# A change to a kernel

A Trainium2 kernel in Tile for eight cores. Each change is traced through the code before it is run; then its result is given, and at the end why.

## The inputs

From the reference program:

~~~python
kernel_name = 'mk_adj_preln_d1_adj_768_d8fa71'
_drawn_inputs = setup_float32
def setup_float32(seed: int = 0):
    np.random.seed(seed)
    _w = jnp.asarray
    def _rec_inputs():
        import jax
        import jax.numpy as jnp
        _gk = jax.random.key(0)
        x = -0.0004039 + 1 * jax.random.normal(jax.random.fold_in(_gk, 1), (128, 64, 768), jnp.float32)
        _w = (1.0 + jnp.arange(64, dtype=jnp.float32)) ** -0.5
        _w = _w / _w.mean()
        _pij = jnp.clip(0.125 * _w[:, None] * _w[None, :], 0.0, 1.0)
        _a = jax.random.uniform(jax.random.fold_in(_gk, 2), (128, 64, 64)) < _pij
        _af = _a.astype(jnp.float32)
        adj = _af
        return x, adj
    x, adj = _rec_inputs()
    def _L0_gnn_setup():
        import jax, jax.numpy as jnp
        import numpy as np
        B, S, H, L = (32, 512, 768, 2)
        def _layer_norm(z, a, b, eps=0.001):
            mu = jnp.mean(z, axis=-1, keepdims=True)
            sigma = jnp.std(z, axis=-1, keepdims=True, ddof=1)
            return (z - mu) / (sigma + eps) * a + b
        key = jax.random.key(0)
        ks = jax.random.split(key, 6)
        hidden_state = jax.random.normal(ks[0], (B, S, H), dtype=jnp.float32)
        adjacency_matrix = (jax.random.uniform(ks[1], (B, S, S)) < 0.2).astype(jnp.float32)
        W_left = 0.05 * jax.random.normal(ks[2], (L, H, H), dtype=jnp.float32)
        W_right = 0.05 * jax.random.normal(ks[3], (L, H, H), dtype=jnp.float32)
        W_lin = 0.05 * jax.random.normal(ks[4], (L, H, H), dtype=jnp.float32)
        b_lin = jnp.zeros((L, H), dtype=jnp.float32)
        ln_a = jnp.ones((L, H), dtype=jnp.float32)
        ln_b = jnp.zeros((L, H), dtype=jnp.float32)
        return {'hidden_state': hidden_state, 'adjacency_matrix': adjacency_matrix, 'W_left': W_left, 'W_right': W_right, 'W_lin': W_lin, 'b_lin': b_lin, 'ln_a': ln_a, 'ln_b': ln_b}
    _L0_gnn_all = _L0_gnn_setup()
    _L0_gnn_in = {k: v for k, v in _L0_gnn_all.items() if k in ('W_left', 'W_right', 'W_lin', 'b_lin', 'ln_a', 'ln_b', )}
    del _L0_gnn_all
    return {
        "x": x,
        "adj": adj,
        "L0_gnn_W_left": _L0_gnn_in["W_left"],
        "L0_gnn_W_right": _L0_gnn_in["W_right"],
        "L0_gnn_W_lin": _L0_gnn_in["W_lin"],
        "L0_gnn_b_lin": _L0_gnn_in["b_lin"],
        "L0_gnn_ln_a": _L0_gnn_in["ln_a"],
        "L0_gnn_ln_b": _L0_gnn_in["ln_b"],
    }
def setup_float32(seed=0):
    import zlib
    import numpy as np
    out = dict(_drawn_inputs(seed))
    spreads = {'L0_gnn_b_lin': (0.0, 0.1), 'L0_gnn_ln_a': (1.0, 0.2), 'L0_gnn_ln_b': (0.0, 0.1)}
    factors = {}
    for name, (base, spread) in spreads.items():
        noise = np.random.default_rng([zlib.crc32(name.encode()), seed]).standard_normal(out[name].shape)
        drawn = base * np.exp(spread * noise) if base else spread * noise
        out[name] = jnp.asarray(drawn.astype(out[name].dtype))
    for name, factor in factors.items():
        out[name] = (out[name] * factor).astype(out[name].dtype)
    return out
def setup_inputs():
    return {k: jnp.asarray(v).astype(jnp.bfloat16) for k, v in setup_float32(0).items()}
~~~

## The kernel

This version passes the check below.

~~~python
import math
from contextlib import ExitStack
import concourse.tile as tile
from concourse import bass, mybir
from concourse.libnrt import PhysicalAddress, logical_to_physical_core_id
from concourse.masks import make_identity
from concourse.kernels.custom_comms.operand import get_peer_info
FP32 = mybir.dt.float32
BF16 = mybir.dt.bfloat16
ACT = mybir.ActivationFunctionType
ALU = mybir.AluOpType
ENG = mybir.EngineType
P = 128
H = 768
HH = H // 2
C = H // P
S = 64
NT = 8
NARMS = 512
def input_shard_spec():
    return {
        "x": (("core_a", "core_b", "hbm"), None, None),
        "adj": (("core_a", "core_b", "hbm"), None, None),
    }
def _core(arm, rank):
    base = arm.logical - arm.logical % 8
    phys = logical_to_physical_core_id(base + rank, arm.node_id_4, trn_type="TRN2")
    return PhysicalAddress.from_phys(phys, node_id=arm.node_id_4)
def kernel(tc, ins, outs):
    nc = tc.nc
    W_l, W_r, W_n = ins["L0_gnn_W_left"], ins["L0_gnn_W_right"], ins["L0_gnn_W_lin"]
    b_lin, ln_a, ln_b = ins["L0_gnn_b_lin"], ins["L0_gnn_ln_a"], ins["L0_gnn_ln_b"]
    xf = ins["x"].rearrange("g s h -> (g s) h")
    adj = ins["adj"]
    outf = outs[0].rearrange("g s h -> (g s) h")
    inv_t = 1.0 / math.sqrt(H)
    with ExitStack() as es, ExitStack() as l0:
        def pool(name, bufs, stack=es, **k):
            return stack.enter_context(tc.tile_pool(name=name, bufs=bufs, **k))
        const = pool("const", 1)
        wpool = pool("w", 1)
        acts = pool("acts", 1)
        npool = pool("n", 2)
        work = pool("work", 2)
        opool = pool("o", 3)
        tailp = pool("tail", 1)
        small = pool("small", 8)
        spool = pool("sc", 2)
        ps_big = pool("psbig", 3, space=bass.MemoryType.PSUM)
        ps_sc = pool("pssc", 2, space=bass.MemoryType.PSUM)
        w0 = pool("w0", 1, l0)
        z0 = pool("z0", 3, l0)
        xt = [acts.tile([P, H], BF16, name=f"x{t}") for t in range(NT)]
        hlt_ = [acts.tile([P, H + 2], BF16, name=f"hl{i}") for i in range(4)]
        bx = [acts.tile([P, H], BF16, name=f"bx{t}") for t in range(NT)]
        h0 = [w0.tile([P, C, P], BF16, name=f"h0_{t}") for t in range(NT)]
        h1 = [acts.tile([P, C, P], BF16, name=f"h1_{t}") for t in range(NT)]
        wl = [w0.tile([P, C, H], BF16, name="wl0"), wpool.tile([P, C, H], BF16, name="wl1")]
        wr = [w0.tile([P, C, H], BF16, name="wr0"), wpool.tile([P, C, H], BF16, name="wr1")]
        wT = [w0.tile([P, C, H], BF16, name="wT0"), wpool.tile([P, C, H], BF16, name="wT1")]
        def tr_tile():
            return ps_big.tile([P, 16, P], BF16, name="big")
        def load_x(t):
            nc.sync.dma_start(out=xt[t][:], in_=xf[t * P : (t + 1) * P, :])
        def load_w(w, src, l, cs=range(C)):
            for c in cs:
                nc.sync.dma_start(out=w[:, c, :], in_=src[l, c * P : (c + 1) * P, :])
        ident = const.tile([P, P], BF16, name="ident")
        make_identity(nc, ident[:])
        ones = const.tile([1, P], BF16, name="ones")
        nc.vector.memset(ones[:], 1.0)
        wsrc = const.tile([P, 512], BF16, name="wsrc")
        nc.vector.memset(wsrc[:], 0.0)
        mhalf = const.tile([P, 1], FP32, name="mhalf")
        phalf = const.tile([P, 1], FP32, name="phalf")
        nc.vector.memset(mhalf[:], -0.5)
        nc.vector.memset(phalf[:], 0.5)
        a1 = const.tile([P, H], BF16, name="a1")
        b1 = const.tile([P, H], BF16, name="b1")
        adj_n = const.tile([P, NT, S], BF16, name="adj_n")
        adj_c = const.tile([P, NT // 2, 2, S], BF16, name="adj_c")
        blin = [const.tile([P, H], BF16, name=f"blin{l}") for l in range(2)]
        ab = [w0.tile([P, H], BF16, name=f"ab{i}") for i in range(2)]
        load_x(0)
        for k in range(2):
            nc.sync.dma_start_transpose(
                out=wT[0][:, :, k * HH : (k + 1) * HH], in_=W_n[0, k * HH : (k + 1) * HH, :]
            )
            if k == 0:
                load_x(1)
        load_w(wl[0], W_l, 0, range(4))
        nc.sync.dma_start(out=blin[0][:], in_=b_lin[0, :].partition_broadcast(P))
        load_w(wl[0], W_l, 0, range(4, C))
        load_x(2)
        load_x(3)
        load_w(wr[0], W_r, 0)
        nc.sync.dma_start(out=adj_n[:], in_=adj.rearrange("(t g) i j -> (g i) t j", g=2))
        for u in range(2):
            for g in range(2):
                nc.sync.dma_start(
                    out=adj_c[u * S : (u + 1) * S, :, g, :],
                    in_=adj.rearrange("(v u g) i j -> u g i v j", u=2, g=2)[u, g],
                )
        nc.sync.dma_start(out=ab[0][:], in_=ln_a[0, :].partition_broadcast(P))
        nc.sync.dma_start(out=ab[1][:], in_=ln_b[0, :].partition_broadcast(P))
        for t in range(4, NT):
            load_x(t)
        nc.sync.dma_start(out=a1[:], in_=ln_a[1, :].partition_broadcast(P))
        nc.sync.dma_start(out=b1[:], in_=ln_b[1, :].partition_broadcast(P))
        nc.sync.dma_start(out=blin[1][:], in_=b_lin[1, :].partition_broadcast(P))
        pT = [const.tile([P, P], BF16, name=f"pT{i}") for i in range(4)]
        for p in pT:
            nc.gpsimd.memset(p[:], 0.0)
        for q in hlt_:
            nc.gpsimd.memset(q[:, H : H + 1], 1.0)
        mLR = const.tile([P, NT, 2, S], BF16, name="mLR")
        adjT = const.tile([P, NT, S], BF16, name="adjT")
        def prep_masks():
            tp = ps_sc.tile([P, 4, P], BF16, name="sc")
            for v in range(NT // 2):
                nc.tensor.transpose(tp[:, v, :], adj_c[:, v].rearrange("p g j -> p (g j)"), ident[:])
            nc.vector.tensor_copy(adjT[:], tp[:, :4].rearrange("p v (u i) -> p (v u) i", u=2))
            for g in range(2):
                rows = slice(g * S, (g + 1) * S)
                nc.gpsimd.affine_select(
                    out=mLR[rows, :, 0, :], in_=adjT[rows], pattern=[[0, NT], [-1, S]], compare_op=ALU.is_ge,
                    fill=0.0, base=0, channel_multiplier=1,
                )
                nc.gpsimd.affine_select(
                    out=mLR[rows, :, 1, :], in_=adj_n[rows], pattern=[[0, NT], [1, S]], compare_op=ALU.is_gt,
                    fill=0.0, base=0, channel_multiplier=-1,
                )
        def stats(src):
            st = small.tile([P, 2, 6], FP32, name="st")
            mv = small.tile([P, 2], FP32, name="mv")
            for k in range(2):
                nc.vector.bn_stats(st[:, k, :], src[:, k * HH : (k + 1) * HH])
            nc.vector.bn_aggr(mv[:], st[:])
            return mv
        xs = {}
        def x_stats(t):
            mv = stats(xt[t][:])
            ve = small.tile([P, 1], FP32, name="ve")
            nc.vector.tensor_scalar(ve[:], mv[:, 1:2], 1e-5, None, op0=ALU.add)
            rs = small.tile([P, 1], FP32, name="rs")
            nc.gpsimd.tensor_tensor(rs[:], ve[:], mhalf[:], op=ALU.pow)
            xs[t] = (mv, rs)
        def x_z(t):
            mv, rs = xs[t]
            z = z0.tile([P, H], BF16, name="zx")
            nc.vector.tensor_scalar(z[:], xt[t][:], mv[:, 0:1], rs[:], op0=ALU.subtract, op1=ALU.mult)
            xs[t] = z
        def x_tr(t):
            tp = tr_tile()
            for c in range(C):
                nc.tensor.transpose(tp[:, c, :], xs[t][:, c * P : (c + 1) * P], ident[:])
            nc.scalar.activation(h0[t][:], tp[:, :C], ACT.Relu)
        def x_bias(t):
            mv, rs = xs[t]
            nm = small.tile([P, 1], FP32, name="nmx")
            nc.vector.tensor_scalar(nm[:], mv[:, 0:1], rs[:], -1.0, op0=ALU.mult, op1=ALU.mult)
            xs[t] = (nm, rs)
        def x_dma(t):
            nm, rs = xs[t]
            zr = z0.tile([P, H], BF16, name="zr")
            nc.scalar.activation(zr[:], xt[t][:], ACT.Relu, bias=nm[:], scale=rs[:])
            nc.sync.dma_start_transpose(out=h0[t][:], in_=zr[:])
        def halves(ap):
            return ap.rearrange("p (k f) -> p k f", k=2)
        def proj(w, h, dst, ks=(0, 1), ps=None):
            if ps is None:
                ps = ps_big.tile([P, 2, 512], FP32, name="big")
            for hc in range(ks[0] * 3, ks[-1] * 3 + 3):
                o = ps[:, hc // 3, (hc % 3) * P : (hc % 3 + 1) * P]
                for oc in range(C):
                    nc.tensor.matmul(
                        o, lhsT=w[:, oc, hc * P : (hc + 1) * P], rhs=h[:, oc, :],
                        start=(oc == 0), stop=(oc == C - 1),
                    )
            if 1 in ks:
                nc.scalar.copy(halves(dst.rearrange("p c n -> p (c n)")), ps[:, :, :HH])
            return ps
        lps = {}
        def LIh(l, t, k):
            last = l == 1 and t == NT - 1
            if k == 0 or last:
                lps[l, t] = ps_big.tile([P, 2, 512], FP32, name="big")
            ps = lps[l, t]
            h = hsrc[l][t]
            for kc in range(C):
                nc.tensor.matmul(
                    ps[:, k, :HH], lhsT=h[:, kc, :], rhs=wT[l][:, kc, k * HH : (k + 1) * HH],
                    start=(kc == 0), stop=(kc == C - 1 and not last),
                )
            if last:
                nc.tensor.matmul(
                    ps[:, k, :HH], lhsT=ones[:], rhs=blin[l][0:1, k * HH : (k + 1) * HH], start=False, stop=True
                )
            if last:
                q = hlt_[t % 4]
                ks = slice(k * HH, (k + 1) * HH)
                nc.scalar.copy(q[:, ks], ps[:, k, :HH])
                hls[l, t] = q
            elif k == 1:
                q = hlt_[t % 4]
                nc.vector.tensor_tensor(halves(q[:, :H]), ps[:, :, :HH], halves(blin[l][:]), op=ALU.add)
                hls[l, t] = q
        def scores(hs, nns, t0, fill=None):
            n = len(hs)
            ps = ps_sc.tile([P, 2, P], FP32, name="sc")
            for i in range(n):
                for kc in range(C):
                    for g in range(2):
                        r = slice(g * S, (g + 1) * S)
                        nc.tensor.matmul(
                            ps[r, i, :], lhsT=hs[i][:, kc, r], rhs=nns[i][:, :, kc, r],
                            start=(kc == 0), stop=(kc == C - 1),
                        )
            pv = ps[:, :n, :].rearrange("p i (d s) -> p i d s", d=2)
            tb = spool.tile([P, 2, 2, S], FP32, name="tb")
            ta = spool.tile([P, 2, S], FP32, name="ta")
            te = spool.tile([P, 2, S], FP32, name="te")
            ts = slice(t0, t0 + n)
            nc.vector.tensor_tensor(tb[:, :n], pv, mLR[:, ts], op=ALU.mult)
            nc.vector.tensor_tensor(ta[:, :n], tb[:, :n, 0, :], tb[:, :n, 1, :], op=ALU.add)
            nc.scalar.activation(te[:, :n], ta[:, :n], ACT.Exp, scale=inv_t)
            if fill is not None:
                fill()
            for i in range(n):
                for g in range(2):
                    r = slice(g * S, (g + 1) * S)
                    nc.vector.tensor_tensor(pT[(t0 + i) % 4][r, r], te[r, i, :], adjT[r, t0 + i, :], op=ALU.mult)
        def attend(t, hlt):
            ps = ps_big.tile([P, 2, 512], FP32, name="big")
            p = pT[t % 4]
            nc.tensor.matmul(ps[:, 1, : HH + 1], lhsT=p[:], rhs=hlt[:, HH : H + 1], start=True, stop=True)
            nc.tensor.matmul(ps[:, 0, :HH], lhsT=p[:], rhs=hlt[:, :HH], start=True, stop=True)
            r = small.tile([P, 1], FP32, name="r")
            nc.vector.tensor_scalar(r[:], ps[:, 1, HH : HH + 1], 1e-10, None, op0=ALU.add)
            nc.vector.reciprocal(r[:], r[:])
            c = work.tile([P, H], BF16, name="c")
            nc.scalar.activation(halves(c[:]), ps[:, :, :HH], ACT.Identity, scale=r[:])
            return c
        def c_stats(c):
            mv = stats(c[:])
            sd = small.tile([P, 1], FP32, name="sd")
            nc.gpsimd.tensor_tensor(sd[:], mv[:, 1:2], phalf[:], op=ALU.pow)
            return mv, sd
        def inv_den(sd):
            ri = small.tile([P, 1], FP32, name="ri")
            nc.vector.tensor_scalar(ri[:], sd[:], math.sqrt(H / (H - 1.0)), 1e-3, op0=ALU.mult, op1=ALU.add)
            nc.vector.reciprocal(ri[:], ri[:])
            return ri
        zq = {}
        hls = {}
        nn = {}
        hsrc = [h0, h1]
        def LI(l, t):
            LIh(l, t, 0)
            LIh(l, t, 1)
        def NL(l, t):
            nn[l, t] = npool.tile([P, 2, C, P], BF16, name=f"nn{t % 2}")
            proj(wl[l], hsrc[l][t], nn[l, t][:, 0])
        def NLa(l, t):
            nn[l, t] = npool.tile([P, 2, C, P], BF16, name=f"nn{t % 2}")
            return proj(wl[l], hsrc[l][t], nn[l, t][:, 0], (0,))
        def NLb(l, t, ps):
            proj(wl[l], hsrc[l][t], nn[l, t][:, 0], (1,), ps)
        def NR(l, t):
            proj(wr[l], hsrc[l][t], nn[l, t][:, 1])
        def NRh(l, t, k, ps=None):
            return proj(wr[l], hsrc[l][t], nn[l, t][:, 1], (k,), ps)
        def SC(l, *g, fill=None):
            scores([hsrc[l][t] for t in g], [nn[l, t] for t in g], g[0], fill)
        def CT0(*g):
            cs = [attend(t, hls[0, t]) for t in g]
            st = [c_stats(c) for c in cs]
            t1s = []
            for t, c, (mv, sd) in zip(g, cs, st):
                t1 = z0.tile([P, H], BF16, name="t0")
                nc.vector.scalar_tensor_tensor(
                    t1[:], c[:], mv[:, 0:1], ab[0][:], op0=ALU.subtract, op1=ALU.mult
                )
                t1s.append(t1)
            for t, t1, (mv, sd) in zip(g, t1s, st):
                ri = inv_den(sd)
                z = z0.tile([P, H], BF16, name="z")
                nc.vector.scalar_tensor_tensor(z[:], t1[:], ri[:], ab[1][:], op0=ALU.mult, op1=ALU.add)
                zq[t] = z
        def h_tr(t):
            zr = z0.tile([P, H], BF16, name="zr")
            nc.scalar.activation(zr[:], zq[t][:], ACT.Relu)
            nc.sync.dma_start_transpose(out=h1[t][:], in_=zr[:])
        def add_bx(t):
            nc.gpsimd.tensor_tensor(bx[t][:], xt[t][:], b1[:], op=ALU.add)
        def warm(n):
            ps = ps_sc.tile([P, 512], FP32, name="sc")
            for i in range(n):
                nc.tensor.matmul(ps[:], lhsT=ident[:], rhs=wsrc[:], start=True, stop=True)
        with tc.manual_schedule(engines={ENG.PE, ENG.DVE, ENG.Activation, ENG.Pool}):
            x_stats(0)
            x_z(0)
            warm(9)
            x_tr(0)
            warm(2)
            x_stats(1)
            LIh(0, 0, 0)
            x_z(1)
            x_tr(1)
            LIh(0, 0, 1)
            nc.sync.dma_start_transpose(out=wT[1][:], in_=W_n[1, :, :])
            load_w(wl[1], W_l, 1)
            load_w(wr[1], W_r, 1)
            x_stats(2)
            LI(0, 1)
            x_z(2)
            x_stats(3)
            NL(0, 0)
            x_z(3)
            x_tr(2)
            NL(0, 1)
            LI(0, 2)
            prep_masks()
            x_tr(3)
            NR(0, 0)
            x_stats(4)
            x_bias(4)
            x_stats(5)
            x_bias(5)
            NR(0, 1)
            x_dma(4)
            x_dma(5)
            LI(0, 3)
            SC(0, 0, 1)
            for a, b, e, f in ((0, 1, 2, 3), (2, 3, 4, 5), (4, 5, 6, 7)):
                if a == 2:
                    LIh(0, e, 1)
                elif a == 4:
                    LI(0, e)
                NL(0, e)
                CT0(a, b)
                NL(0, f)
                if a == 2:
                    x_dma(6)
                NR(0, e)
                if a == 2:
                    x_dma(7)
                NR(0, f)
                if a > 0:
                    h_tr(a - 2)
                    LI(0, f)
                else:
                    LIh(0, 4, 0)
                SC(0, e, f)
                if a == 0:
                    for t in (6, 7):
                        x_stats(t)
                        x_bias(t)
                else:
                    h_tr(b - 2)
                for t in (a, b):
                    add_bx(t)
            LI(1, 0)
            NL(1, 0)
            CT0(6, 7)
            add_bx(6)
            add_bx(7)
            NL(1, 1)
            h_tr(4)
            NR(1, 0)
            h_tr(5)
            NR(1, 1)
            h_tr(6)
            LI(1, 1)
            h_tr(7)
            l0.close()
            recv = pool("recv", 1).tile([P, NT, 7, H], BF16, name="recv")
            with tc.collective(replica_groups=[list(range(8))], shared_outs=[recv[:]], sems=NT + 4) as cc:
                def exchange(t, parts, sems, nrow):
                    rows = [slice(g * P // nrow, (g + 1) * P // nrow) for g in range(nrow)]
                    pieces = [(o, cs, rs) for o, cs in parts for rs in rows]
                    for arm in tc.SwitchCoreId([ENG.Pool, ENG.SP], n=NARMS):
                        rank = arm.logical % 8
                        if rank == 0:
                            if t == 0:
                                cc.wait_entry_barrier(synchronizes=[])
                            total = sum(
                                get_peer_info(_core(arm, r), arm.pa).peer_dma_mask.bit_count() for r in range(1, 8)
                            )
                            for o, cs in parts:
                                nc.sync.dma_start(out=outf[t * P : (t + 1) * P, cs], in_=o[:])
                            for sem, (o, cs, rs) in zip(sems, pieces):
                                cc.wait_inc(cc.sems[sem], total, acquire=[recv[rs, t, :, cs]])
                                nc.sync.dma_start(
                                    out=outf[NT * P :, cs].rearrange("(r t p) h -> t p r h", r=7, p=P)[t, rs],
                                    in_=recv[rs, t, :, cs],
                                )
                        else:
                            dst = _core(arm, 0)
                            for sem, (o, cs, rs) in zip(sems, pieces):
                                cc.remote_dma(
                                    recv[rs, t, rank - 1, cs], o[rs, :], remote_sem=cc.sems[sem],
                                    pid=dst.pnc, routing_id=dst.rid,
                                    dma_engine_mask=get_peer_info(arm.pa, dst).peer_dma_mask,
                                )
                def send(t, o):
                    if t < 6:
                        exchange(t, [(o, slice(0, H))], [t], 1)
                    else:
                        exchange(t, [(o, slice(0, H))], [6, 7], 2)
                def emit(t, o, v):
                    nc.vector.tensor_tensor(o[:], v[:], xt[t][:], op=ALU.max)
                    send(t, o)
                def CTa(*g):
                    cs = [attend(t, hls[1, t]) for t in g]
                    return [(t, c, *c_stats(c)) for t, c in zip(g, cs)]
                def scale1(t, c, mv, sd):
                    t1 = work.tile([P, H], BF16, name="t1")
                    nc.vector.scalar_tensor_tensor(
                        t1[:], c[:], mv[:, 0:1], a1[:], op0=ALU.subtract, op1=ALU.mult
                    )
                    return t1
                def finish1v(t, t1, sd, ri=None):
                    if ri is None:
                        ri = inv_den(sd)
                    v = work.tile([P, H], BF16, name="v")
                    nc.vector.scalar_tensor_tensor(v[:], t1[:], ri[:], bx[t][:], op0=ALU.mult, op1=ALU.add)
                    return v
                def finish1(t, t1, sd):
                    emit(t, opool.tile([P, H], BF16, name="o"), finish1v(t, t1, sd))
                def put(t, v):
                    emit(t, opool.tile([P, H], BF16, name="o"), v)
                def CTv(t):
                    ((_, c, mv, sd),) = CTa(t)
                    return finish1v(t, scale1(t, c, mv, sd), sd)
                def CT1(*g):
                    for t, c, mv, sd in CTa(*g):
                        finish1(t, scale1(t, c, mv, sd), sd)
                def CTlast(t, mid):
                    ps = [ps_big.tile([P, 2, 512], FP32, name="big") for k in range(2)]
                    p = pT[t % 4]
                    q = hls[1, t]
                    nc.tensor.matmul(ps[0][:, 1, 0:1], lhsT=p[:], rhs=q[:, H : H + 1], start=True, stop=True)
                    nc.tensor.matmul(ps[0][:, 0, :HH], lhsT=p[:], rhs=q[:, :HH], start=True, stop=True)
                    nc.tensor.matmul(ps[1][:, 0, :HH], lhsT=p[:], rhs=q[:, HH:H], start=True, stop=True)
                    r = small.tile([P, 1], FP32, name="r")
                    nc.vector.tensor_scalar(r[:], ps[0][:, 1, 0:1], 1e-10, None, op0=ALU.add)
                    nc.vector.reciprocal(r[:], r[:])
                    mid()
                    c = [tailp.tile([P, HH], BF16, name=f"c_{k}") for k in range(2)]
                    st = small.tile([P, 2, 6], FP32, name="st")
                    mv = small.tile([P, 2], FP32, name="mv")
                    nc.scalar.activation(c[0][:], ps[0][:, 0, :HH], ACT.Identity, scale=r[:])
                    nc.scalar.activation(c[1][:], ps[1][:, 0, :HH], ACT.Identity, scale=r[:])
                    for k in range(2):
                        nc.vector.bn_stats(st[:, k, :], c[k][:])
                    nc.vector.bn_aggr(mv[:], st[:])
                    sd = small.tile([P, 1], FP32, name="sd")
                    nc.gpsimd.tensor_tensor(sd[:], mv[:, 1:2], phalf[:], op=ALU.pow)
                    t1 = [tailp.tile([P, HH], BF16, name=f"t1_{k}") for k in range(2)]
                    cols = [slice(k * HH, (k + 1) * HH) for k in range(2)]
                    for k in range(2):
                        nc.vector.scalar_tensor_tensor(
                            t1[k][:], c[k][:], mv[:, 0:1], a1[:, cols[k]], op0=ALU.subtract, op1=ALU.mult
                        )
                    ri = inv_den(sd)
                    v = [tailp.tile([P, HH], BF16, name=f"v_{k}") for k in range(2)]
                    o = [tailp.tile([P, HH], BF16, name=f"o_{k}") for k in range(2)]
                    nc.scalar.activation(t1[1][:], t1[1][:], ACT.Identity, scale=ri[:])
                    nc.vector.scalar_tensor_tensor(
                        v[0][:], t1[0][:], ri[:], bx[t][:, cols[0]], op0=ALU.mult, op1=ALU.add
                    )
                    nc.vector.tensor_tensor(o[0][:], v[0][:], xt[t][:, cols[0]], op=ALU.max)
                    nc.vector.tensor_tensor(v[1][:], t1[1][:], bx[t][:, cols[1]], op=ALU.add)
                    nc.vector.tensor_tensor(o[1][:], v[1][:], xt[t][:, cols[1]], op=ALU.max)
                    exchange(t, list(zip(o, cols)), range(8, 12), 2)
                SC(1, 0, 1)
                LI(1, 2)
                NL(1, 2)
                CT1(0, 1)
                NL(1, 3)
                NR(1, 2)
                NR(1, 3)
                LI(1, 3)
                SC(1, 2, 3)
                LI(1, 4)
                NL(1, 4)
                p2, p3 = CTa(2, 3)
                finish1(2, scale1(*p2), p2[3])
                t3 = scale1(*p3)
                NR(1, 4)
                LIh(1, 5, 0)
                v3 = []
                SC(1, 4, fill=lambda: v3.append(finish1v(3, t3, p3[3])))
                put(3, v3[0])
                LIh(1, 5, 1)
                NL(1, 5)
                v4 = CTv(4)
                NR(1, 5)
                LIh(1, 6, 0)
                SC(1, 5, fill=lambda: put(4, v4))
                LIh(1, 6, 1)
                NL(1, 6)
                v5 = CTv(5)
                NR(1, 6)
                pl = NLa(1, 7)
                SC(1, 6, fill=lambda: put(5, v5))
                NLb(1, 7, pl)
                pr = NRh(1, 7, 0)
                (p6,) = CTa(6)
                t6 = scale1(*p6)
                NRh(1, 7, 1, pr)
                LIh(1, 7, 0)
                r6 = []
                SC(1, 7, fill=lambda: r6.append(inv_den(p6[3])))
                LIh(1, 7, 1)
                v6 = finish1v(6, t6, None, r6[0])
                CTlast(7, lambda: put(6, v6))
~~~

## The check

Each version is built for the chip and then run in the instruction-level simulator with its race detector on. The run must end, and the outputs must be finite and agree with the reference within bounds. A version can fail by a data race, a semaphore race, a deadlock, NaN or inf, wrong values, a read of memory that it has not written, or a refusal by the build. The simulator fills memory that was never written with NaN and refuses most reads of bytes that still belong to an earlier tile. Tile gives a tile its slot at its first write; tiles of one tag take their slots in the order in which the code first writes them, while other ready work may be reordered; a deadlock over slots is found when the kernel is built.

## Change 1, to the kernel above

~~~diff
--- before.py
+++ after.py
@@ -50,6 +50,7 @@
         ps_sc = pool("pssc", 2, space=bass.MemoryType.PSUM)
         w0 = pool("w0", 1, l0)
         z0 = pool("z0", 3, l0)
+        zz = pool("zz", 4, l0)
         xt = [acts.tile([P, H], BF16, name=f"x{t}") for t in range(NT)]
         hlt_ = [acts.tile([P, H + 2], BF16, name=f"hl{i}") for i in range(4)]
         bx = [acts.tile([P, H], BF16, name=f"bx{t}") for t in range(NT)]
@@ -90,8 +91,8 @@
                 load_x(1)
         load_w(wl[0], W_l, 0, range(4))
         nc.sync.dma_start(out=blin[0][:], in_=b_lin[0, :].partition_broadcast(P))
+        load_x(2)
         load_w(wl[0], W_l, 0, range(4, C))
-        load_x(2)
         load_x(3)
         load_w(wr[0], W_r, 0)
         nc.sync.dma_start(out=adj_n[:], in_=adj.rearrange("(t g) i j -> (g i) t j", g=2))
@@ -284,7 +285,7 @@
                 t1s.append(t1)
             for t, t1, (mv, sd) in zip(g, t1s, st):
                 ri = inv_den(sd)
-                z = z0.tile([P, H], BF16, name="z")
+                z = zz.tile([P, H], BF16, name="z")
                 nc.vector.scalar_tensor_tensor(z[:], t1[:], ri[:], ab[1][:], op0=ALU.mult, op1=ALU.add)
                 zq[t] = z
         def h_tr(t):
@@ -339,13 +340,16 @@
                     LI(0, e)
                 NL(0, e)
                 CT0(a, b)
+                if a == 2:
+                    x_stats(7)
+                    x_bias(7)
                 NL(0, f)
                 if a == 2:
                     x_dma(6)
                 NR(0, e)
+                NR(0, f)
                 if a == 2:
                     x_dma(7)
-                NR(0, f)
                 if a > 0:
                     h_tr(a - 2)
                     LI(0, f)
@@ -353,9 +357,8 @@
                     LIh(0, 4, 0)
                 SC(0, e, f)
                 if a == 0:
-                    for t in (6, 7):
-                        x_stats(t)
-                        x_bias(t)
+                    x_stats(6)
+                    x_bias(6)
                 else:
                     h_tr(b - 2)
                 for t in (a, b):
@@ -486,14 +489,13 @@
                 LI(1, 4)
                 NL(1, 4)
                 p2, p3 = CTa(2, 3)
-                finish1(2, scale1(*p2), p2[3])
-                t3 = scale1(*p3)
+                v2 = finish1v(2, scale1(*p2), p2[3])
                 NR(1, 4)
                 LIh(1, 5, 0)
-                v3 = []
-                SC(1, 4, fill=lambda: v3.append(finish1v(3, t3, p3[3])))
-                put(3, v3[0])
+                SC(1, 4, fill=lambda: put(2, v2))
                 LIh(1, 5, 1)
+                v3 = finish1v(3, scale1(*p3), p3[3])
+                put(3, v3)
                 NL(1, 5)
                 v4 = CTv(4)
                 NR(1, 5)
@@ -501,18 +503,35 @@
                 SC(1, 5, fill=lambda: put(4, v4))
                 LIh(1, 6, 1)
                 NL(1, 6)
-                v5 = CTv(5)
+                (p5,) = CTa(5)
+                t5 = scale1(*p5)
                 NR(1, 6)
                 pl = NLa(1, 7)
-                SC(1, 6, fill=lambda: put(5, v5))
+                r5 = []
+                SC(1, 6, fill=lambda: r5.append(inv_den(p5[3])))
                 NLb(1, 7, pl)
-                pr = NRh(1, 7, 0)
-                (p6,) = CTa(6)
-                t6 = scale1(*p6)
-                NRh(1, 7, 1, pr)
+                v5 = finish1v(5, t5, None, r5[0])
+                c6 = attend(6, hls[1, 6])
+                put(5, v5)
+                mv6, sd6 = c_stats(c6)
+                t6 = scale1(6, c6, mv6, sd6)
+                NR(1, 7)
                 LIh(1, 7, 0)
+                v6 = [tailp.tile([P, HH], BF16, name=f"w{k}") for k in range(2)]
+                o6 = [tailp.tile([P, HH], BF16, name=f"q{k}") for k in range(2)]
+                cols6 = [slice(k * HH, (k + 1) * HH) for k in range(2)]
                 r6 = []
-                SC(1, 7, fill=lambda: r6.append(inv_den(p6[3])))
+                def half6(k):
+                    if k == 0:
+                        r6.append(inv_den(sd6))
+                    nc.vector.scalar_tensor_tensor(
+                        v6[k][:], t6[:, cols6[k]], r6[0][:], bx[6][:, cols6[k]], op0=ALU.mult, op1=ALU.add
+                    )
+                    if k == 1:
+                        nc.vector.tensor_tensor(o6[1][:], v6[1][:], xt[6][:, cols6[1]], op=ALU.max)
+                SC(1, 7, fill=lambda: half6(0))
+                nc.vector.tensor_tensor(o6[0][:], v6[0][:], xt[6][:, cols6[0]], op=ALU.max)
                 LIh(1, 7, 1)
-                v6 = finish1v(6, t6, None, r6[0])
-                CTlast(7, lambda: put(6, v6))
+                half6(1)
+                exchange(6, list(zip(o6, cols6)), [6, 7], 1)
+                CTlast(7, lambda: None)
~~~

### Trace

1. Hunks in order.
 - A pool `zz` (4 slots) is opened on `l0`.
 - `load_x(2)` moves ahead of the last two `wl[0]` loads.
 - Tile `z` in `CT0` goes from `z0` (3 slots) to `zz`.
 - `x_stats(7)`/`x_bias(7)` move from the end of trip a=0 to after `CT0(2, 3)`. `x_dma(7)` moves behind `NR(0, f)`. Only tile 6 keeps its statistics at a=0.
 - Layer 1: tile 2's output moves into the fill of `SC(1, 4)`, and tile 3 is finished after `LIh(1, 5, 1)`. Tile 5 is split into `t5`, `r5`, `v5`, and `attend(6)` precedes `put(5, v5)`. `NR(1, 7)` is whole again.
 - Tile 6 is finished in column halves in new `tailp` tags `w0`, `w1`, `q0`, `q1`. It is sent by `exchange(6, list(zip(o6, cols6)), [6, 7], 1)`, and `mid` becomes empty.

2. Does SBUF still hold everything? The peak has `recv` open after `l0.close()`. Bytes per partition, with small tiles rounded up to 32:
 - const: ident 256, ones 256, wsrc 1024, the two halves 64, a1 and b1 3072, adj_n 1024, adj_c 1024, blin 3072, pT 1024, mLR 2048, adjT 1024; total 13888.
 - wpool: 3 x 9216 = 27648.
 - acts: x 12288, hl 4 x 1568 = 6272, bx 12288, h1 12288; total 43136.
 - npool: 2 tags x 2 x 3072 = 12288. work: 3 x 2 x 1536 = 9216. opool: 4608.
 - tailp: 8 x 768 = 6144 plus 4 x 768 = 3072; total 9216.
 - small: 8 x (64 + 7 x 32) = 2304. spool: 2 x (1024 + 512 + 512) = 4096.
 - The sum is 126400. `recv` is 8 x 7 x 768 x 2 = 86016, giving 212416.
 The Trainium skill's SBUF page gives about 208 KiB usable after the descriptor scratch, which is 212992. That leaves 576 bytes. It fits by this count, but an unseen builder reserve above 576 bytes would refuse it. The earlier `l0` phase has w0 43008, z0 3 x 4608 = 13824 and zz 6144, together 62976, which is smaller than `recv`.

3. Can `z` block? `CT0(0, 1)` takes slots 0 and 1; `CT0(2, 3)` takes 2 and 3. `h_tr(0)` and `h_tr(1)` read the first two at a=2. `CT0(4, 5)` at a=4 therefore reuses slots whose reader was issued earlier. `h_tr(2)` and `h_tr(3)` follow, then `CT0(6, 7)` takes slots 2 and 3. No ring forms.

4. Are tile 7's statistics there in time? At a=2, `x_stats(7)` sets `xs[7] = (mv, rs)`, `x_bias(7)` makes it `(nm, rs)`, and `x_dma(7)` comes later in the same trip. `x_dma(6)` reads `xs[6]` set at the end of a=0. `rs` has eight tiles in eight slots, one per t, so none is recycled. `h0[7]` is first read at a=4 by `NL(0, f)` with f=7. The `zr` order 4, 5, 6, 7, 0, 1 over three slots waits only on transposes already issued. `load_x(2)` writes `xt[2]` well before `x_stats(2)`, whatever its SP place.

5. Tiles 2 and 3 of layer 1: `c` has two slots, c2 and c3. c2 is read by `scale1(*p2)`, c3 by `scale1(*p3)` after `LIh(1, 5, 1)`. The next `c` is from `CTv(4)`, which follows both. `v2` is read in the fill and `v3` at once, so `v4` finds v2 read. `p3` keeps its `mv` and `sd`; between `CTa(2, 3)` and the use no other `mv` or `sd` is made, against 8 slots.
 Is `pT` overwritten early? `SC(1, 4)` writes `pT[0]`, last read by `attend(0)`; `SC(1, 5)` writes `pT[1]`, read by `attend(1)`; `SC(1, 6)` and `SC(1, 7)` write entries read in `CTa(2, 3)`. All of those reads stand earlier.

6. PSUM tag `big`, three slots of two banks. From `CTa(5)` the first writes run: A5, NR6, pl, A6, NR7, L7 half 0, L7 half 1, and the two of `CTlast`.
 - A6 needs A5's slot, freed by the `c5` activation on ScalarE, earlier in program order.
 - NR7 takes NR6's, freed by its copy. L7 half 0 takes pl's, freed by the copy in `NLb`, issued before `attend(6)`.
 - L7 half 1 takes A6's, freed by the c6 activation. `CTlast` takes NR7's and that of L7 half 0, whose copies are issued.
 Every evacuation precedes its successor in the code, so the ordered queues cannot cycle. `attend(6)` needs `pT[2]` from `SC(1, 6)` and `hls[1, 6]` from `LIh(1, 6, 1)`; both come first.

7. Names and operands of tile 5: `(p5,) = CTa(5)` is `(5, c, mv, sd)`, so `p5[3]` is sd. `finish1v(5, t5, None, r5[0])` skips `inv_den`. The fill runs inside `scores` before `r5[0]` is indexed. `NR(1, 7)` fills `nn[1, 7][:, 1]` and `NLa`/`NLb` fill index 0, both before `SC(1, 7)`.

8. Tile 6: is each half written before it is read?
 `half6(0)` in the fill makes `r6[0]` from `sd6` and writes `v6[0]`; the `max` after `SC` writes `o6[0]`. `half6(1)` writes `v6[1]` and `o6[1]`. `t6` holds [128, 768] from `scale1(6, c6, mv6, sd6)`, and slices 0:384 and 384:768 match `bx[6]` and `xt[6]`. The scalar is fp32 [P, 1], the tensors bf16 SBUF tiles starting at partition 0, so the quadrant hazard on the Vector page is not raised. `bx[6]` was written by `add_bx(6)`. `r6[0]` is not recycled before `half6(1)`. `CTlast` tags are `c_`, `t1_`, `v_`, `o_`, none equal to the new four.

9. Does the semaphore count agree? With `nrow` 1, `rows` is [0:128] and `pieces` has two entries: columns 0:384 on sem 6, 384:768 on sem 7. Each sender issues one `remote_dma` per sem, as before with row halves, so the `total` formula still counts one DMA from each of ranks 1 to 7. Tile 7 uses 8 to 11 and tiles 0 to 5 their own, so no sem is shared. Destination `recv[0:128, 6, rank - 1, cs]` and source `o[rs, :]` are both [128, 384]. The `acquire` region equals the one then copied to `outf`. Rank 0 copies its own `o` halves by `cs`.

10. Could the exchanges hang the Pool queue? `put(5, v5)` stands before the `sd6` power on Pool. If rank 0 waits there, it needs only what other ranks send for tile 5, and their branches contain no `wait_inc`. `exchange(6)` now precedes `CTlast`'s power in the same way. The wait ends, late at worst.

11. Weighing: no missing writer, wrong index, shared semaphore or slot cycle was found. The riskiest new access is the column-half send of tile 6; it is closed by the `pieces` pairing with `[6, 7]` and the unchanged `total`. The residual doubt is the 576 bytes of SBUF, which would show as a build refusal. The forecast is a pass.

Verdict before the run: it passes the check (chance of passing: 80 in 100).

### Result

The version passed the check.

## Why change 1 passed

A near version deadlocked:

~~~text
concourse.bass_interp.DeadlockException: Deadlock detected!
Tile z_971 (needed by I-972, InstTensorScalarPtr from kernel.py::288) is waiting for a slot of tag 'z' (without tag= or offset=, a tile's tag is its name) of pool 'z0' (bufs=3); all of that tag's slots are held by z_706, z_711, z_966.
If the tiles on a line above must be live at the same time, raise bufs= for their tag or give some of them another tag.
Core 0, ins I-975, InstBNStats from kernel.py::137 deadlocked waiting for instruction I-972, InstTensorScalarPtr from kernel.py::288 to start in instruction I-975
[cut]
~~~

From that version to this one:

~~~diff
--- before.py
+++ after.py
@@ -51,4 +51,5 @@
         w0 = pool("w0", 1, l0)
         z0 = pool("z0", 3, l0)
+        zz = pool("zz", 4, l0)
         xt = [acts.tile([P, H], BF16, name=f"x{t}") for t in range(NT)]
         hlt_ = [acts.tile([P, H + 2], BF16, name=f"hl{i}") for i in range(4)]
@@ -285,5 +286,5 @@
             for t, t1, (mv, sd) in zip(g, t1s, st):
                 ri = inv_den(sd)
-                z = z0.tile([P, H], BF16, name="z")
+                z = zz.tile([P, H], BF16, name="z")
                 nc.vector.scalar_tensor_tensor(z[:], t1[:], ri[:], ab[1][:], op0=ALU.mult, op1=ALU.add)
                 zq[t] = z
~~~

The riskiest place is the `z` ring against the moved statistics of tile 7. `CT0(0, 1)` and `CT0(2, 3)` write four `z` tiles before `h_tr(0)`, the first reader of any of them, appears in the code. With three slots the fourth `z` (z_971, written by I-972) must wait on DVE for the Relu of `h_tr(0)`.

In the a=2 trip that Relu stands on the Activation queue behind `x_dma(7)`. Its Relu needs `nm` and `rs`, which `x_stats(7)` and `x_bias(7)` now produce from DVE work after `CT0(a, b)`, behind I-972 (`rs` itself is written on Pool, from the `ve` that DVE computes). This closes a cycle. The message gives the three holders z_706, z_711 and z_966, and I-975, a BNStats, waiting for I-972; it is likely the first of `x_stats(7)`. The Activation leg comes from the code, since the message is cut.

`zz = pool("zz", 4, l0)` with `z = zz.tile(...)` gives the fourth tile its own slot. `CT0(4, 5)` and `CT0(6, 7)` then reuse slots whose `h_tr` stands earlier in the code.

The kernel before the change had three slots too, but did tile 7's statistics at the end of a=0, ahead of I-972's counterpart. The rule comes from the code's order and the message: a slot wait must not depend on work queued behind the waiter.

On a chip. No chip run of this version is shown, and a pass in the simulator leaves that open.

The trace in hindsight. Step 3 decided it: four slots, and each reuse follows its `h_tr`. It closes the real risk but does not connect `z` to `x_dma(7)` and the moved `x_stats(7)`, and step 11 ranked the column-half send as riskiest instead.

Step 10 is false in "The wait ends, late at worst": `cc.wait_inc` executes no wait by default and holds no engine; rank 0's later reads and writes of the `acquire` regions wait, here the `nc.sync` copies out of `recv`. Its "If rank 0 waits there" was a guess.

The recount of step 2 agrees: 126400 + 86016 = 212416, which is 576 below 212992. The pass settles that doubt of step 11. Slot order in step 6 and the two pieces on two semaphores in step 9 also recount correctly.

To carry over. When statistics that feed an activation are moved behind a group of tile writes on DVE, count that tag's writes before its first reader, and check whether the reader on the Activation queue stands behind work needing those statistics.
